# A change to a kernel

A Trainium2 kernel in Tile for eight cores. Each change is traced through the code before it is run; then its result is given, and at the end why.

## The inputs

From the reference program:

~~~python
kernel_name = 'mk_vit_tower_d1_tok_img256_r4_304ad4'
~~~

The reference program's inputs, by name, type and shape, before any split over the cores:

~~~text
x: bfloat16 [4, 64, 64, 64]
L0_tok_conv1_w: bfloat16 [16, 64]
L0_tok_conv1_b: bfloat16 [16]
L0_tok_bn_gamma: bfloat16 [16]
L0_tok_bn_beta: bfloat16 [16]
L0_tok_bn_mean: bfloat16 [16]
L0_tok_bn_var: bfloat16 [16]
L0_tok_conv2_w: bfloat16 [9, 16]
L0_tok_conv2_b: bfloat16 [9]
L0_attn_Wq: bfloat16 [64, 64]
L0_attn_bq: bfloat16 [64]
L0_attn_Wk: bfloat16 [64, 64]
L0_attn_bk: bfloat16 [64]
L0_attn_Wv: bfloat16 [64, 64]
L0_attn_bv: bfloat16 [64]
L0_ffn_router_w: bfloat16 [32, 64]
L0_ffn_router_b: bfloat16 [32]
L0_ffn_W1: bfloat16 [32, 64, 16]
L0_ffn_b1: bfloat16 [32, 16]
L0_ffn_W2: bfloat16 [32, 16, 64]
L0_ffn_b2: bfloat16 [32, 64]
~~~

## The kernel

This version passes the check below.

~~~python
import numpy as np
import ml_dtypes
import concourse.bass as bass
from concourse import mybir
from concourse.libnrt import (
    PhysicalAddress,
    get_dma_mask_from_physical,
    logical_to_physical_core_id,
)
BF = mybir.dt.bfloat16
F32 = mybir.dt.float32
I32 = mybir.dt.int32
AF = mybir.ActivationFunctionType
OP = mybir.AluOpType
AX = mybir.AxisListType.X
ET = mybir.EngineType
BIG = 1e30
S4_LIMIT = (56.0 / 8.0) ** 4
G0_LIMIT = 14.0 ** 2
EPS = 1e-5
NP = 30
LAG = 2
def input_shard_spec():
    return {"x": (("core_a", "core_b"), None, None, None)}
def _consts():
    p = np.arange(128)
    ident = (p[:, None] == p[None, :]).astype(np.float32)
    def shift(d):
        m = np.zeros((128, 128), np.float32)
        for a in range(128):
            b = a + d
            if 0 <= b < 128 and a // 64 == b // 64:
                m[a, b] = 1.0
        return m
    expand = np.zeros((128, 512), np.float32)
    for e in range(32):
        expand[64 + e, e * 16:(e + 1) * 16] = -BIG
        expand[96 + e, e * 16:(e + 1) * 16] = 1.0
    later = np.zeros((128, 512 + 128), np.float32)
    for e in range(32):
        later[96 + e, (e + 1) * 16:512] = -BIG
        later[96 + e, 512 + e] = 1.0
        later[96 + e, 512 + e + 1:544] = -BIG
        later[64 + e, 512 + e] = -BIG
    c = np.concatenate([ident, shift(-1), shift(1), expand, later], axis=1)
    return c.astype(ml_dtypes.bfloat16)
def kernel(tc, ins, outs):
    nc = tc.nc
    out = outs[0]
    x = ins["x"]
    cf_d = nc.inline_tensor(np.tile(np.eye(32, dtype=np.float32), (1, 4)), name="cf32")
    cb_d = nc.inline_tensor(_consts(), name="cbf")
    stage = nc.dram_tensor("stage", [16 * 8 * 2 * 4096], BF)
    pools = [
        tc.tile_pool(name="sb", bufs=1),
        tc.tile_pool(name="wk", bufs=2),
        tc.tile_pool(name="ps", bufs=2, space=bass.MemoryType.PSUM),
    ]
    sb, wk, ps = [p.__enter__() for p in pools]
    def T(name, shape, dt=BF):
        return sb.tile(shape, dt, name=name)
    xC = T("xC", [64, 64, 64])
    xB = T("xB", [128, 16, 64])
    c1T = T("c1T", [64, 32])
    w2s = T("w2s", [9, 17])
    bn = T("bn", [32, 5])
    rp = T("rp", [32, 128], F32)
    cb = T("cb", [128, 1536])
    wqk = T("wqk", [64, 2, 64])
    bq = T("bq", [64, 1])
    wv = T("wv", [128, 64])
    bvb = T("bvb", [128, 64])
    rwT = T("rwT", [64, 32])
    rbb = T("rbb", [128, 32])
    W1x = T("W1x", [128, 640])
    b1b = T("b1b", [128, 512])
    W2s = T("W2s", [128, 5, 64])
    eps = T("eps", [128, 1], F32)
    junk = T("junk", [128, 512])
    c2w = T("c2w", [9, 4, 32])
    wdT = T("wdT", [128, 9, 68])
    ones = T("ones", [128, 1], F32)
    dum = T("dum", [128, 1], F32)
    mhalf = T("mhalf", [128, 4], F32)
    nc.vector.memset(bn[:, 0:1], 1.0)
    nc.vector.memset(bn[:, 1:2], 0.0)
    nc.vector.memset(bn[:, 2:3], 1.0)
    nc.gpsimd.memset(bn[:, 3:5], 0.0)
    nc.gpsimd.memset(W2s[:, 4, :], 0.0)
    nc.vector.memset(c1T[:], 0.0)
    nc.vector.memset(eps[:], EPS)
    nc.vector.memset(junk[:], 0.0)
    def bnv(i):
        return bn[0:16, i:i + 1]
    def bsrc(k):
        return ins["L0_tok_" + k].rearrange("(o z) -> o z", z=1)
    xf = x[0]
    nc.sync.dma_start(xC[:, 0:32, :], xf[:, 0:32, :])
    nc.scalar.dma_start(xC[:, 32:64, :], xf[:, 32:64, :])
    nc.gpsimd.dma_start(rp[:], cf_d[:, :])
    nc.gpsimd.dma_start(bnv(3), bsrc("conv1_b"))
    nc.sync.dma_start(c1T[:, 0:16], ins["L0_tok_conv1_w"].rearrange("o c -> c o"))
    nc.scalar.dma_start(bnv(0), bsrc("bn_var"))
    nc.gpsimd.dma_start(bnv(4), bsrc("bn_mean"))
    nc.sync.dma_start(bnv(1), bsrc("bn_gamma"))
    nc.scalar.dma_start(w2s[:, 0:16], ins["L0_tok_conv2_w"][:, :])
    nc.gpsimd.dma_start(bnv(2), bsrc("bn_beta"))
    pid = nc.sync.partition_id()
    half = nc.sync.snap(pid % 2)
    for a in range(2):
        nc.sync.dma_start(
            xB[a * 64:(a + 1) * 64, :, :],
            xf[bass.ds(half * 32 + a * 16, 16), :, :].rearrange("t h w -> h t w"),
        )
    nc.scalar.dma_start(w2s[:, 16:17], ins["L0_tok_conv2_b"].rearrange("(k z) -> k z", z=1))
    nc.gpsimd.dma_start(cb[:, 0:384], cb_d[:, 0:384])
    nc.sync.dma_start(wqk[:, 0, :], ins["L0_attn_Wq"][:, :])
    nc.sync.dma_start(wqk[:, 1, :], ins["L0_attn_Wk"][:, :])
    nc.gpsimd.dma_start(bq[:], ins["L0_attn_bq"].rearrange("(o z) -> o z", z=1))
    for z in range(2):
        nc.gpsimd.dma_start(wv[64 * z:64 * z + 64, :], ins["L0_attn_Wv"][:, :])
    nc.sync.dma_start(bvb[:], ins["L0_attn_bv"].rearrange("(z k) -> z k", z=1).to_broadcast([128, 64]))
    nc.sync.dma_start(rwT[:], ins["L0_ffn_router_w"].rearrange("e d -> d e"))
    nc.sync.dma_start(rbb[:], ins["L0_ffn_router_b"].rearrange("(z k) -> z k", z=1).to_broadcast([128, 32]))
    nc.sync.dma_start(cb[64:128, 384:1536], cb_d[64:128, 384:1536])
    nc.sync.dma_start(W1x[0:64, 0:512].rearrange("d (e h) -> d e h", h=16), ins["L0_ffn_W1"].rearrange("e d h -> d e h"))
    nc.sync.dma_start(b1b[96:128, :], ins["L0_ffn_b1"].rearrange("(z e) h -> z (e h)", z=1).to_broadcast([32, 512]))
    nc.sync.dma_start(W2s[:, 0:4, :], ins["L0_ffn_W2"].rearrange("(j e) h d -> (e h) j d", j=4))
    nc.sync.dma_start(W2s[0:32, 4, :], ins["L0_ffn_b2"][:, :])
    ident = cb[:, 0:128]
    sh_m = {-1: cb[:, 128:256], 0: cb[:, 0:128], 1: cb[:, 256:384]}
    nc.scalar.activation(dum[:], eps[:], AF.Sqrt)
    nc.gpsimd.memset(mhalf[:], -0.5)
    nc.vector.memset(c2w[:], 0.0)
    nc.vector.memset(wdT[:], 0.0)
    nc.vector.memset(ones[:], 1.0)
    nc.gpsimd.memset(W1x[0:64, 512:640], 0.0)
    def warm(n):
        j_ps = ps.tile([128, 512], F32, name="j_ps", tag="m")
        for _ in range(n):
            nc.tensor.matmul(j_ps[:], junk[:, 0:128], junk[:], start=True, stop=True)
    manual = tc.manual_schedule(engines={ET.PE, ET.Activation, ET.DVE})
    manual.__enter__()
    warm(7)
    sd = T("sd", [32, 1], F32)
    nc.scalar.activation(sd[:], bn[:, 0:1], AF.Sqrt, bias=eps[0:32])
    dmn = T("dmn", [32, 1], F32)
    nc.vector.tensor_tensor(dmn[:], bn[:, 3:4], bn[:, 4:5], OP.subtract)
    sb2 = T("sb2", [32, 2], F32)
    nc.vector.reciprocal(sd[:], sd[:])
    nc.vector.tensor_tensor(sb2[:, 0:1], bn[:, 1:2], sd[:], OP.mult)
    nc.vector.scalar_tensor_tensor(sb2[:, 1:2], dmn[:], sb2[:, 0:1], bn[:, 2:3], OP.mult, OP.add)
    sbp = ps.tile([128, 2], F32, name="sbp", tag="m")
    nc.tensor.matmul(sbp[:], rp[:], sb2[:], start=True, stop=True)
    sbr = T("sbr", [128, 2], F32)
    nc.vector.tensor_copy(sbr[:], sbp[:])
    y_sb = T("y_sb", [128, 16, 2, 64])
    for hh in range(2):
        y_ps = ps.tile([128, 16, 32], F32, name="y_ps", tag="o")
        for g in range(4):
            nc.tensor.matmul(
                y_ps[32 * g:32 * g + 32].rearrange("p w h -> p (w h)"),
                c1T[:],
                xC[:, hh * 32:hh * 32 + 32, 16 * g:16 * g + 16].rearrange("c h w -> c w h"),
                start=True, stop=True, tile_position=(0, 32 * g),
            )
        nc.scalar.activation(
            y_sb[:, :, 0, hh * 32:hh * 32 + 32], y_ps[:],
            AF.Relu, bias=sbr[:, 1:2], scale=sbr[:, 0:1],
        )
        nc.vector.tensor_copy(y_sb[:, :, 1, hh * 32:hh * 32 + 32], y_sb[:, :, 0, hh * 32:hh * 32 + 32])
    nc.vector.tensor_copy(
        c2w[:, :, 0:17], w2s[:].rearrange("k (g o) -> k g o", g=1).to_broadcast([9, 4, 17]))
    w_ps = ps.tile([128, 16], BF, name="w_ps", tag="m")
    nc.tensor.transpose(w_ps[:, 0:9], c2w[:].rearrange("k g o -> k (g o)"), ident[0:9, 0:9])
    c2T = T("c2T", [128, 9])
    nc.vector.tensor_copy(c2T[:], w_ps[:, 0:9])
    wd_ps = [ps.tile([128, 2, 512], F32, name="wd_ps", tag="S") for _ in range(2)]
    for wl in range(16):
        for g in range(4):
            nc.tensor.matmul(
                wd_ps[g // 2][:, g % 2, wl * 9:wl * 9 + 9],
                y_sb[32 * g:32 * g + 17, wl, :, :].rearrange("p a h -> p (a h)"),
                c2T[32 * g:32 * g + 17, :],
                start=True, stop=True, tile_position=(32 * g, 0),
            )
    wdT4 = wdT[:].rearrange("p (i j) w -> p j i w", j=3)
    for gp in range(2):
        src = wd_ps[gp][:, :, 0:144].rearrange("p g (w i j) -> p j i g w", i=3, j=3)
        for j in range(3):
            s0 = 2 + 32 * gp + j - 1
            args = (wdT4[:, j, :, s0:s0 + 32].rearrange("p i (g w) -> p i g w", w=16), src[:, j])
            if (j + gp) % 2:
                nc.scalar.copy(*args)
            else:
                nc.vector.tensor_copy(*args)
    wdS = T("wdS", [128, 2, 204])
    for q, i in enumerate((0, 2)):
        sh_ps = ps.tile([128, 204], F32, name="sh_ps", tag="m")
        nc.tensor.matmul(sh_ps[:], sh_m[i - 1], wdT[:, 3 * i:3 * i + 3, :].rearrange("p a w -> p (a w)"), start=True, stop=True)
        nc.scalar.copy(wdS[:, q, :], sh_ps[:])
    def wslice(i, j):
        if i == 1:
            return wdT[:, 3 + j:4 + j, 2:66]
        return wdS[:, i // 2, j * 68 + 2:j * 68 + 66].rearrange("p (a w) -> p a w", a=1)
    wT = T("wT", [64, 2, 2, 64])
    AA = T("AA", [128, 128])
    AT = T("AT", [64, 64])
    g08 = T("g08", [128, 1], F32)
    nrm = T("nrm", [64, 2], F32)
    fli = T("fli", [1, 1], I32)
    def weights():
        tq = ps.tile([64, 2, 64], BF, name="tq", tag="m")
        for z in range(2):
            nc.tensor.transpose(tq[:, z, :], wqk[:, z, :], ident[0:64, 0:64])
        for z in range(2):
            nc.scalar.copy(wT[:, :, z, :], tq[:])
        wq2 = wT[:, 0, :, :].rearrange("p a d -> p (a d)")
        wk2 = wT[:, 1, :, :].rearrange("p a d -> p (a d)")
        a_ps = ps.tile([128, 260], F32, name="a_ps", tag="m")
        nc.tensor.matmul(a_ps[:, 0:128], wq2, wk2, start=True, stop=True)
        nc.tensor.matmul(a_ps[:, 192:193], wk2, bq[:], start=True, stop=True)
        nc.tensor.matmul(a_ps[0:64, 128:192], wT[:, 1, 0, :], wT[:, 0, 0, :], start=True, stop=True)
        nc.scalar.copy(AA[:], a_ps[:, 0:128])
        nc.scalar.activation(g08[:], a_ps[:, 192:193], AF.Copy, scale=0.125)
        nc.scalar.copy(AT[:], a_ps[0:64, 128:192])
        n_ps = ps.tile([64, 64], F32, name="n_ps", tag="m")
        nc.tensor.matmul(n_ps[:], AT[:], AT[:], start=True, stop=True)
        nsq = T("nsq", [64, 64], F32)
        nc.scalar.activation(nsq[:], n_ps[:], AF.Square, accum_out=nrm[:, 0:1])
        nc.scalar.activation(nrm[:, 1:2], g08[0:64], AF.Square, scale=8.0)
        f_ps = ps.tile([1, 2], F32, name="f_ps", tag="m")
        nc.tensor.matmul(f_ps[:], ones[0:64], nrm[:], start=True, stop=True)
        return f_ps
    def flags(f_ps):
        flf = T("flf", [1, 2], F32)
        nc.vector.tensor_scalar(flf[:, 0:1], f_ps[:, 0:1], S4_LIMIT, None, OP.is_gt)
        nc.vector.tensor_scalar(flf[:, 1:2], f_ps[:, 1:2], G0_LIMIT, None, OP.is_gt)
        nc.vector.tensor_tensor(fli[:], flf[:, 0:1], flf[:, 1:2], OP.max)
    xh = T("xh", [128, 16, 64])
    xr = T("xr", [128, 16, 64])
    cc_cm = tc.collective(
        replica_groups=[list(range(8))],
        shared_outs=[xr[:], stage[:]],
        sems=6,
    )
    cc = cc_cm.__enter__()
    def route(arm, r):
        node = arm.node_id_4 & 1
        base = arm.logical - arm.logical % 8
        ph = logical_to_physical_core_id(base + r, node, trn_type="TRN2")
        pa = PhysicalAddress.from_phys(ph)
        return pa, get_dma_mask_from_physical(arm.pa.phys, ph)
    def send(hf):
        sl = slice(hf * 8, hf * 8 + 8)
        for arm in tc.SwitchCoreId([ET.Pool], n=256):
            pa, mask = route(arm, (arm.logical % 8) ^ 1)
            cc.remote_dma(
                xr[:, sl, :], xh[:, sl, :], remote_sem=cc.sems[hf],
                pid=pa.pnc, routing_id=pa.rid, dma_engine_mask=mask,
            )
    def recv(hf):
        sl = slice(hf * 8, hf * 8 + 8)
        for arm in tc.SwitchCoreId([ET.Pool], n=256):
            pa, mask = route(arm, (arm.logical % 8) ^ 1)
            cc.wait_inc(cc.sems[hf], bin(mask).count("1"), acquire=[xr[:, sl, :]])
    CH = [(0, 4), (4, 4), (8, 4), (12, 4)]
    outv = out.rearrange("b (k a t h) w -> (b k a) t (h w)", k=2, a=2, t=16)
    y_all = T("y_all", [128, 16, 64])
    def gather(c):
        t0, nt = CH[c]
        tsl = slice(t0, t0 + nt)
        st = stage[t0 * 65536:(t0 + nt) * 65536].rearrange("(r a t h w) -> r a t h w", r=8, a=2, t=nt, w=64)
        for arm in tc.SwitchCoreId([ET.Pool, ET.SP], n=256):
            r = arm.logical % 8
            if r == 0:
                inc = 0
                for q in range(1, 8):
                    node = arm.node_id_4 & 1
                    base = arm.logical - arm.logical % 8
                    pq = logical_to_physical_core_id(base + q, node, trn_type="TRN2")
                    inc += bin(get_dma_mask_from_physical(pq, arm.pa.phys)).count("1")
                for a in range(2):
                    nc.sync.dma_start(
                        outv[a, tsl, :].rearrange("t (h w) -> h t w", w=64),
                        y_all[64 * a:64 * a + 64, tsl, :],
                    )
                cc.wait_inc(cc.sems[2 + c], inc, acquire=[stage[t0 * 65536:(t0 + nt) * 65536]])
                nc.sync.dma_start(
                    outv[2:16, tsl, :].rearrange("r t e -> r (t e)"),
                    st[1:8].rearrange("r a t h w -> (r a) (t h w)"),
                )
            else:
                pa, mask = route(arm, 0)
                cc.remote_dma(
                    st[r].rearrange("a t h w -> a h t w"),
                    y_all[:, tsl, :], remote_sem=cc.sems[2 + c],
                    pid=pa.pnc, routing_id=pa.rid, dma_engine_mask=mask,
                )
    hres = T("hres", [128, 16, 64], F32)
    xT = T("xT", [128, 16, 128])
    Va = T("Va", [128, 32, 65])
    G = T("G", [128, 16, 128])
    osb = T("osb", [128, 16, 65], F32)
    nc.gpsimd.memset(Va[:, :, 64:65], 1.0)
    nc.gpsimd.memset(osb[:], 0.0)
    def bc(ap, n, m=64):
        return ap.rearrange("p (t z) -> p t z", z=1).to_broadcast([128, n, m])
    def transposes(src, hf, base, act):
        k0 = base // 2 + 4 * hf
        tp = ps.tile([128, 4, 128], BF, name="tp", tag="m")
        for k in range(4):
            s = 8 * hf + 2 * k
            nc.tensor.transpose(tp[:, k, :], src[:, s:s + 2, :].rearrange("p t d -> p (t d)"), ident)
        if act:
            nc.scalar.copy(xT[:, k0:k0 + 2, :], tp[:, 0:2, :])
            nc.vector.tensor_copy(xT[:, k0 + 2:k0 + 4, :], tp[:, 2:4, :])
        else:
            nc.vector.tensor_copy(xT[:, k0:k0 + 4, :], tp[:])
    def values(hf, base):
        k0 = base // 2 + 4 * hf
        vp = [ps.tile([128, 4, 64], F32, name="vp", tag="m") for _ in range(2)]
        for k in range(4):
            for r in range(2):
                rs = slice(64 * r, 64 * r + 64)
                nc.tensor.matmul(vp[r][:, k, :], xT[rs, k0 + k, :], wv[rs, :], start=True, stop=True, tile_position=(64 * r, 0))
        Vv = Va[:, 2 * k0:2 * k0 + 8, 0:64].rearrange("p (k r) d -> p r k d", r=2)
        for r in range(2):
            nc.vector.tensor_tensor(
                Vv[:, r], vp[r][:],
                bvb[:].rearrange("p (a d) -> p a d", a=1).to_broadcast([128, 4, 64]), OP.add)
    def queries(hf, c, act):
        gp = [ps.tile([128, 2, 128], F32, name="gp", tag="m") for _ in range(2)]
        t0 = 8 * hf + 4 * c
        Gv = G[:, t0:t0 + 4, :].rearrange("p (k r) q -> p r k q", r=2)
        k0 = t0 // 2
        for r in range(2):
            rs = slice(64 * r, 64 * r + 64)
            nc.tensor.matmul(
                gp[r][:].rearrange("p k q -> p (k q)"), AA[rs, :],
                xT[rs, k0:k0 + 2, :].rearrange("p k q -> p (k q)"), start=True, stop=True, tile_position=(64 * r, 0))
        for r in range(2):
            args = (Gv[:, r], gp[r][:])
            if act and r == 0:
                nc.scalar.activation(*args, AF.Identity, bias=g08[:], scale=0.125)
            else:
                nc.vector.tensor_scalar(*args, 0.125, g08[:], OP.mult, OP.add)
    ORDER = [(1, 1), (1, 0), (0, 1), (0, 0), (2, 1), (2, 0), (1, 2), (0, 2), (2, 2)]
    POOL = ((1, 2), (2, 2))
    def products(hf, which, prs):
        t0 = hf * 8
        for i, j in ORDER:
            if ((i, j) in POOL) != which:
                continue
            pr = prs[(i, j)] = wk.tile([128, 8, 64], BF, name="pr", bufs=18)
            eng = nc.gpsimd if which else nc.vector
            eng.tensor_tensor(pr[:], xB[:, t0:t0 + 8, :], wslice(i, j).to_broadcast([128, 8, 64]), OP.mult)
            yield
    def accumulate(prs):
        h_ps = ps.tile([128, 8, 64], F32, name="h_ps", tag="o")
        for n, (i, j) in enumerate(ORDER):
            lo, hi = (0, 64) if j == 1 else ((0, 63) if j == 0 else (1, 64))
            ol = lo - (j - 1)
            nc.tensor.matmul(
                h_ps[:, :, ol:ol + hi - lo], sh_m[1 - i], prs[(i, j)][:, :, lo:hi],
                start=(n == 0), stop=(n == 8), skip_group_check=True,
            )
        return h_ps
    def centre(h_ps, n):
        nmu = wk.tile([128, n], F32, name="nmu")
        nc.vector.tensor_reduce(nmu[:], h_ps, AX, OP.add)
        nc.vector.tensor_scalar(nmu[:], nmu[:], -1.0 / 64, None, OP.mult)
        xc = wk.tile([128, n, 64], BF, name="xc")
        nc.vector.tensor_tensor(xc[:], h_ps, bc(nmu[:], n), OP.add)
        return xc
    P = {}
    o_t = {}
    def qk(c, u):
        t0, nt = CH[c]
        m = 4 // nt
        s = ps.tile([128, 2, 512], F32, name="s", tag="S")
        for k in range(m):
            for r in range(2):
                rs = slice(64 * r, 64 * r + 64)
                nc.tensor.matmul(
                    s[:, r, k * 512 // m:(k + 1) * 512 // m], xT[rs, u * m + k, :],
                    G[rs, t0:t0 + nt, :].rearrange("p t q -> p (t q)"), start=True, stop=True, tile_position=(64 * r, 0))
        p = wk.tile([128, 2, 512], BF, name="p", bufs=NP)
        nc.scalar.activation(p[:], s[:], AF.Exp)
        P[(c, u)] = p
    def pv(c, u):
        t0, nt = CH[c]
        m = 4 // nt
        if u == 0:
            o_t[c] = [ps.tile([128, nt, 65], F32, name="o_ps", tag="o") for _ in range(2)]
        p = P.pop((c, u))
        for k in range(m):
            for z in range(2):
                for t in range(nt):
                    for r in range(2):
                        rs = slice(64 * r, 64 * r + 64)
                        q0 = (k * nt + t) * 128
                        nc.tensor.matmul(
                            o_t[c][r][:, t, :], p[rs, z, q0:q0 + 128], Va[rs, 2 * (u * m + k) + z, :],
                            start=(u == 0 and k == 0 and z == 0 and t == 0), stop=(u * m + k == 15 and z == 1),
                            tile_position=(64 * r, 0), skip_group_check=True)
    def bias1():
        nc.gpsimd.tensor_copy(W1x[64:96, 0:512], cb[64:96, 384:896])
        nc.gpsimd.tensor_copy(W1x[64:128, 512:640], cb[64:128, 1408:1536])
        nc.gpsimd.tensor_tensor(W1x[96:128, 0:512], b1b[96:128, :], cb[96:128, 384:896], OP.mult)
        nc.gpsimd.tensor_tensor(W1x[96:128, 0:512], W1x[96:128, 0:512], cb[96:128, 896:1408], OP.add)
    def ffn(c, last):
        t0, nt = CH[c]
        tsl = slice(t0, t0 + nt)
        o = osb[:, tsl, :]
        for r in range(2):
            nc.vector.tensor_tensor(o, o, o_t[c][r][:], OP.add)
        li = wk.tile([128, nt], F32, name="li")
        nc.vector.reciprocal(li[:], o[:, :, 64])
        h2 = wk.tile([128, nt, 64], F32, name="h2")
        nmu = wk.tile([128, nt], F32, name="nmu2")
        for t in range(nt):
            nc.vector.scalar_tensor_tensor(
                h2[:, t, :], o[:, t, 0:64], li[:, t:t + 1], hres[:, t0 + t, :], OP.mult, OP.add, accum_out=nmu[:, t:t + 1])
        nc.vector.tensor_scalar(nmu[:], nmu[:], -1.0 / 64, None, OP.mult)
        xc = wk.tile([128, nt, 64], BF, name="xc2")
        nc.vector.tensor_tensor(xc[:], h2[:], bc(nmu[:], nt), OP.add)
        sq = wk.tile([128, nt, 64], F32, name="sq2")
        var = wk.tile([128, nt], F32, name="var2")
        std = wk.tile([128, nt], F32, name="std")
        rs = wk.tile([128, nt], F32, name="rs2")
        if not last:
            yield
        X2 = wk.tile([128, nt, 128], BF, name="X2")
        tp = ps.tile([64, nt, 128], BF, name="tp2", tag="m")
        for t in range(nt):
            nc.tensor.transpose(tp[:, t, :], xc[:, t, :], ident)
        if last:
            nc.scalar.activation(sq[:], xc[:], AF.Square)
            nc.vector.tensor_reduce(var[:], sq[:], AX, OP.add)
            nc.scalar.copy(X2[0:64], tp[:])
            nc.scalar.activation(std[:], var[:], AF.Sqrt, bias=eps[:], scale=1.0 / 64)
        else:
            nc.gpsimd.tensor_tensor(sq[:], xc[:], xc[:], OP.mult)
            nc.vector.tensor_copy(X2[0:64], tp[:])
            yield
            nc.vector.tensor_reduce(var[:], sq[:], AX, OP.add)
            nc.gpsimd.tensor_scalar(var[:], var[:], 1.0 / 64, EPS, OP.mult, OP.add)
            nc.gpsimd.tensor_tensor(rs[:], var[:], mhalf[:, 0:nt], OP.pow)
            yield
            yield
            nc.vector.tensor_tensor(std[:], var[:], rs[:], OP.mult)
        lg = wk.tile([128, nt, 32], F32, name="lg")
        nc.vector.tensor_tensor(
            lg[:], rbb[:].rearrange("p (t z) -> p t z", t=1).to_broadcast([128, nt, 32]), bc(std[:], nt, 32), OP.mult)
        lp = ps.tile([128, nt, 32], F32, name="lp", tag="m")
        for t in range(nt):
            nc.tensor.matmul(lp[:, t, :], X2[0:64, t, :], rwT[:], start=True, stop=True)
        nc.vector.tensor_tensor(lg[:], lp[:], lg[:], OP.add)
        if last:
            nc.vector.reciprocal(rs[:], std[:])
        mx = wk.tile([128, nt], F32, name="mxl")
        nc.vector.tensor_reduce(mx[:], lg[:], AX, OP.max)
        oh = wk.tile([128, nt, 2, 32], BF, name="oh")
        nc.vector.tensor_tensor(oh[:, :, 0, :], lg[:], bc(mx[:], nt, 32), OP.is_lt)
        for t in range(nt):
            nc.vector.tensor_scalar(oh[:, t, 1, :], lg[:, t, :], mx[:, t:t + 1], std[:, t:t + 1], OP.is_ge, OP.mult)
        if not last:
            yield
            yield
        tpo = ps.tile([64, nt, 128], BF, name="tpo", tag="m")
        for t in range(nt):
            nc.tensor.transpose(tpo[:, t, :], oh[:, t, :, :].rearrange("p a e -> p (a e)"), ident)
        if last:
            hn = nt // 2
            nc.scalar.copy(X2[64:128, 0:hn], tpo[:, 0:hn])
            nc.vector.tensor_copy(X2[64:128, hn:nt], tpo[:, hn:nt])
        else:
            nc.vector.tensor_copy(X2[64:128], tpo[:])
        hid = wk.tile([128, 5, nt * 128], BF, name="hid")
        for j in range(5):
            if not last:
                yield
            hp = ps.tile([128, nt * 128], F32, name="hp", tag="m")
            nc.tensor.matmul(hp[:], W1x[:, j * 128:(j + 1) * 128], X2[:].rearrange("p t q -> p (t q)"), start=True, stop=True)
            if last and j % 2 == 0:
                nc.scalar.activation(hid[:, j, :], hp[:], AF.Relu)
            else:
                nc.vector.tensor_scalar(hid[:, j, :], hp[:], 0.0, None, OP.max)
        if not last:
            yield
            yield
        op = ps.tile([128, nt, 64], F32, name="op", tag="m")
        for t in range(nt):
            for j in range(5):
                nc.tensor.matmul(op[:, t, :], hid[:, j, t * 128:(t + 1) * 128], W2s[:, j, :], start=(j == 0), stop=(j == 4), skip_group_check=True)
        if not last:
            yield
        yo = wk.tile([128, nt, 64], F32, name="yo")
        for t in range(nt):
            nc.vector.scalar_tensor_tensor(yo[:, t, :], op[:, t, :], rs[:, t:t + 1], h2[:, t, :], OP.mult, OP.add)
        nc.vector.tensor_tensor(y_all[:, tsl, :], yo[:], h2[:], OP.max)
        gather(c)
    pr0, pr1 = {}, {}
    for _ in products(0, True, pr0):
        pass
    for _ in products(1, True, pr1):
        pass
    for _ in products(0, False, pr0):
        pass
    f_ps = weights()
    warm(1)
    p1 = products(1, False, pr1)
    h0 = accumulate(pr0)
    next(p1)
    xc = centre(h0[:], 8)
    sq = wk.tile([128, 8, 64], F32, name="sq")
    nc.scalar.activation(sq[:], xc[:], AF.Square)
    next(p1)
    var = wk.tile([128, 8], F32, name="var")
    nc.vector.tensor_reduce(var[:], sq[:], AX, OP.add)
    nc.scalar.activation(var[:], var[:], AF.Sqrt, bias=eps[:], scale=1.0 / 64)
    nc.scalar.activation(dum[:], eps[:], AF.Exp)
    nc.vector.reciprocal(var[:], var[:])
    nc.vector.tensor_tensor(xh[:, 0:8, :], xc[:], bc(var[:], 8), OP.mult)
    send(0)
    transposes(xh, 0, 0, True)
    queries(0, 0, True)
    queries(0, 1, True)
    nc.scalar.copy(hres[:, 0:8, :], h0[:])
    def head1():
        for _ in p1:
            pass
        h1 = accumulate(pr1)
        yield
        xc = centre(h1[:], 8)
        nc.vector.tensor_copy(hres[:, 8:16, :], h1[:])
        sq = wk.tile([128, 8, 64], F32, name="sq")
        nc.gpsimd.tensor_tensor(sq[:], xc[:], xc[:], OP.mult)
        var = wk.tile([128, 8], F32, name="var")
        rs = wk.tile([128, 8], F32, name="rs")
        nc.vector.tensor_reduce(var[:], sq[:], AX, OP.add)
        for z in range(2):
            zs = slice(4 * z, 4 * z + 4)
            nc.gpsimd.tensor_scalar(var[:, zs], var[:, zs], 1.0 / 64, EPS, OP.mult, OP.add)
            nc.gpsimd.tensor_tensor(rs[:, zs], var[:, zs], mhalf[:], OP.pow)
            nc.vector.tensor_tensor(xh[:, 8 + 4 * z:12 + 4 * z, :], xc[:, zs, :], bc(rs[:, zs], 4), OP.mult)
        send(1)
        for _ in range(5):
            yield
        transposes(xh, 1, 0, False)
        yield
        queries(1, 0, False)
        queries(1, 1, False)
        flags(f_ps)
    def partner(hf):
        recv(hf)
        transposes(xr, hf, 16, False)
        yield
        values(hf, 16)
        yield
    side = []
    def run_side():
        for g in list(side):
            try:
                next(g)
            except StopIteration:
                side.remove(g)
    def nun(c):
        return 4 * CH[c][1]
    pend = [(c, u) for c in range(len(CH)) for u in range(nun(c))]
    born = {}
    def slot(n, c, u, npv):
        qk(c, u)
        born[(c, u)] = n
        for _ in range(npv):
            if pend and born.get(pend[0], n) <= n - LAG:
                drain()
    def drain():
        f = pend.pop(0)
        pv(*f)
        if f[1] == nun(f[0]) - 1:
            side.append(ffn(f[0], f[0] == len(CH) - 1))
    seq = [(0, k) for k in range(4)] + [(1, k) for k in range(4)]
    seq += [(0, k) for k in range(4, 8)] + [(1, k) for k in range(4, 8)]
    seq += [(0, k) for k in range(8, 16)] + [(1, k) for k in range(8, 16)]
    seq += [(c, u) for c in range(2, len(CH)) for u in range(nun(c))]
    side.append(head1())
    for n, (c, u) in enumerate(seq):
        slot(n, c, u, 0 if n < 12 else 2)
        if n == 7:
            while side:
                run_side()
            values(0, 0)
            values(1, 0)
            bias1()
        if n == 10:
            side.append(partner(0))
        if n == 12:
            side.append(partner(1))
        run_side()
    nc.scalar.activation(dum[:], eps[:], AF.Sqrt)
    while pend:
        drain()
    while side:
        run_side()
    manual.__exit__(None, None, None)
    cc_cm.__exit__(None, None, None)
    for p in reversed(pools):
        p.__exit__(None, None, None)
~~~

## The check

Each version is built for the chip and then run in the instruction-level simulator with its race detector on. The run must end, and the outputs must be finite and agree with the reference within bounds. A version can fail by a data race, a semaphore race, a deadlock, NaN or inf, wrong values, a read of memory that it has not written, or a refusal by the build. The simulator fills memory that was never written with NaN and refuses most reads of bytes that still belong to an earlier tile. Tile gives a tile its slot at its first write; tiles of one tag take their slots in the order in which the code first writes them, while other ready work may be reordered; a deadlock over slots is found when the kernel is built.

## Change 1, to the kernel above

~~~diff
--- before.py
+++ after.py
@@ -242,7 +242,7 @@
     cc_cm = tc.collective(
         replica_groups=[list(range(8))],
         shared_outs=[xr[:], stage[:]],
-        sems=6,
+        sems=7,
     )
     cc = cc_cm.__enter__()
     def route(arm, r):
@@ -264,7 +264,7 @@
         for arm in tc.SwitchCoreId([ET.Pool], n=256):
             pa, mask = route(arm, (arm.logical % 8) ^ 1)
             cc.wait_inc(cc.sems[hf], bin(mask).count("1"), acquire=[xr[:, sl, :]])
-    CH = [(0, 4), (4, 4), (8, 4), (12, 4)]
+    CH = [(0, 4), (4, 4), (8, 4), (12, 2), (14, 2)]
     outv = out.rearrange("b (k a t h) w -> (b k a) t (h w)", k=2, a=2, t=16)
     y_all = T("y_all", [128, 16, 64])
     def gather(c):
@@ -306,17 +306,6 @@
     nc.gpsimd.memset(osb[:], 0.0)
     def bc(ap, n, m=64):
         return ap.rearrange("p (t z) -> p t z", z=1).to_broadcast([128, n, m])
-    def transposes(src, hf, base, act):
-        k0 = base // 2 + 4 * hf
-        tp = ps.tile([128, 4, 128], BF, name="tp", tag="m")
-        for k in range(4):
-            s = 8 * hf + 2 * k
-            nc.tensor.transpose(tp[:, k, :], src[:, s:s + 2, :].rearrange("p t d -> p (t d)"), ident)
-        if act:
-            nc.scalar.copy(xT[:, k0:k0 + 2, :], tp[:, 0:2, :])
-            nc.vector.tensor_copy(xT[:, k0 + 2:k0 + 4, :], tp[:, 2:4, :])
-        else:
-            nc.vector.tensor_copy(xT[:, k0:k0 + 4, :], tp[:])
     def values(hf, base):
         k0 = base // 2 + 4 * hf
         vp = [ps.tile([128, 4, 64], F32, name="vp", tag="m") for _ in range(2)]
@@ -358,6 +347,10 @@
             yield
     def accumulate(prs):
         h_ps = ps.tile([128, 8, 64], F32, name="h_ps", tag="o")
+        for _ in accumulate_steps(prs, h_ps):
+            pass
+        return h_ps
+    def accumulate_steps(prs, h_ps):
         for n, (i, j) in enumerate(ORDER):
             lo, hi = (0, 64) if j == 1 else ((0, 63) if j == 0 else (1, 64))
             ol = lo - (j - 1)
@@ -365,7 +358,7 @@
                 h_ps[:, :, ol:ol + hi - lo], sh_m[1 - i], prs[(i, j)][:, :, lo:hi],
                 start=(n == 0), stop=(n == 8), skip_group_check=True,
             )
-        return h_ps
+            yield
     def centre(h_ps, n):
         nmu = wk.tile([128, n], F32, name="nmu")
         nc.vector.tensor_reduce(nmu[:], h_ps, AX, OP.add)
@@ -388,10 +381,10 @@
         p = wk.tile([128, 2, 512], BF, name="p", bufs=NP)
         nc.scalar.activation(p[:], s[:], AF.Exp)
         P[(c, u)] = p
-    def pv(c, u):
+    def pv(c, u, start, stop):
         t0, nt = CH[c]
         m = 4 // nt
-        if u == 0:
+        if start:
             o_t[c] = [ps.tile([128, nt, 65], F32, name="o_ps", tag="o") for _ in range(2)]
         p = P.pop((c, u))
         for k in range(m):
@@ -402,19 +395,22 @@
                         q0 = (k * nt + t) * 128
                         nc.tensor.matmul(
                             o_t[c][r][:, t, :], p[rs, z, q0:q0 + 128], Va[rs, 2 * (u * m + k) + z, :],
-                            start=(u == 0 and k == 0 and z == 0 and t == 0), stop=(u * m + k == 15 and z == 1),
+                            start=(start and k == 0 and z == 0 and t == 0), stop=(stop and k == m - 1 and z == 1),
                             tile_position=(64 * r, 0), skip_group_check=True)
     def bias1():
         nc.gpsimd.tensor_copy(W1x[64:96, 0:512], cb[64:96, 384:896])
         nc.gpsimd.tensor_copy(W1x[64:128, 512:640], cb[64:128, 1408:1536])
         nc.gpsimd.tensor_tensor(W1x[96:128, 0:512], b1b[96:128, :], cb[96:128, 384:896], OP.mult)
         nc.gpsimd.tensor_tensor(W1x[96:128, 0:512], W1x[96:128, 0:512], cb[96:128, 896:1408], OP.add)
+    def collect(c):
+        t0, nt = CH[c]
+        o = osb[:, t0:t0 + nt, :]
+        for r in range(2):
+            nc.vector.tensor_tensor(o, o, o_t[c][r][:], OP.add)
     def ffn(c, last):
         t0, nt = CH[c]
         tsl = slice(t0, t0 + nt)
         o = osb[:, tsl, :]
-        for r in range(2):
-            nc.vector.tensor_tensor(o, o, o_t[c][r][:], OP.add)
         li = wk.tile([128, nt], F32, name="li")
         nc.vector.reciprocal(li[:], o[:, :, 64])
         h2 = wk.tile([128, nt, 64], F32, name="h2")
@@ -430,6 +426,7 @@
         std = wk.tile([128, nt], F32, name="std")
         rs = wk.tile([128, nt], F32, name="rs2")
         if not last:
+            yield
             yield
         X2 = wk.tile([128, nt, 128], BF, name="X2")
         tp = ps.tile([64, nt, 128], BF, name="tp2", tag="m")
@@ -481,7 +478,10 @@
         for j in range(5):
             if not last:
                 yield
-            hp = ps.tile([128, nt * 128], F32, name="hp", tag="m")
+            if last:
+                hp = ps.tile([128, nt * 128], F32, name="hpl", tag="S")
+            else:
+                hp = ps.tile([128, nt * 128], F32, name="hp", tag="m")
             nc.tensor.matmul(hp[:], W1x[:, j * 128:(j + 1) * 128], X2[:].rearrange("p t q -> p (t q)"), start=True, stop=True)
             if last and j % 2 == 0:
                 nc.scalar.activation(hid[:, j, :], hp[:], AF.Relu)
@@ -508,38 +508,67 @@
         pass
     for _ in products(0, False, pr0):
         pass
-    f_ps = weights()
-    warm(1)
     p1 = products(1, False, pr1)
     h0 = accumulate(pr0)
+    warm(2)
+    f_ps = weights()
+    warm(6)
     next(p1)
-    xc = centre(h0[:], 8)
-    sq = wk.tile([128, 8, 64], F32, name="sq")
-    nc.scalar.activation(sq[:], xc[:], AF.Square)
-    next(p1)
-    var = wk.tile([128, 8], F32, name="var")
-    nc.vector.tensor_reduce(var[:], sq[:], AX, OP.add)
-    nc.scalar.activation(var[:], var[:], AF.Sqrt, bias=eps[:], scale=1.0 / 64)
+    sums = T("sums", [128, 2, 4], F32)
+    var0 = T("var0", [128, 2, 4], F32)
+    xc0 = T("xc0", [128, 2, 4, 64])
+    sq0 = T("sq0", [128, 2, 4, 64], F32)
+    for z in range(2):
+        nc.vector.tensor_reduce(sums[:, z], h0[:, 4 * z:4 * z + 4, :], AX, OP.add)
+    for z in range(2):
+        nc.vector.tensor_scalar(sums[:, z], sums[:, z], -1.0 / 64, None, OP.mult)
+    for z in range(2):
+        nc.vector.tensor_tensor(xc0[:, z], h0[:, 4 * z:4 * z + 4, :], bc(sums[:, z], 4), OP.add)
+        nc.scalar.activation(sq0[:, z], xc0[:, z], AF.Square)
+    for z in range(2):
+        nc.vector.tensor_reduce(var0[:, z], sq0[:, z], AX, OP.add)
+        nc.scalar.activation(var0[:, z], var0[:, z], AF.Sqrt, bias=eps[:], scale=1.0 / 64)
     nc.scalar.activation(dum[:], eps[:], AF.Exp)
-    nc.vector.reciprocal(var[:], var[:])
-    nc.vector.tensor_tensor(xh[:, 0:8, :], xc[:], bc(var[:], 8), OP.mult)
+    for z in range(2):
+        nc.vector.reciprocal(var0[:, z], var0[:, z])
+        nc.vector.tensor_tensor(xh[:, 4 * z:4 * z + 4, :], xc0[:, z], bc(var0[:, z], 4), OP.mult)
     send(0)
-    transposes(xh, 0, 0, True)
+    def keys(src, t0, base, act):
+        k0 = (base + t0) // 2
+        tp = ps.tile([128, 2, 128], BF, name="tp", tag="m")
+        for k in range(2):
+            nc.tensor.transpose(tp[:, k, :], src[:, t0 + 2 * k:t0 + 2 * k + 2, :].rearrange("p t d -> p (t d)"), ident)
+        if act:
+            nc.scalar.copy(xT[:, k0:k0 + 2, :], tp[:])
+        else:
+            nc.vector.tensor_copy(xT[:, k0:k0 + 2, :], tp[:])
+    keys(xh, 0, 0, False)
     queries(0, 0, True)
-    queries(0, 1, True)
-    nc.scalar.copy(hres[:, 0:8, :], h0[:])
+    keys(xh, 4, 0, True)
     def head1():
+        queries(0, 1, False)
+        next(p1)
+        yield
+        nc.vector.tensor_copy(hres[:, 0:8, :], h0[:])
         for _ in p1:
             pass
-        h1 = accumulate(pr1)
+        yield
+        values(0, 0)
+        yield
+        h1 = ps.tile([128, 8, 64], F32, name="h_ps", tag="o")
+        acc = accumulate_steps(pr1, h1)
+        for n in range(3):
+            for _ in range(3):
+                next(acc)
+            yield
         yield
         xc = centre(h1[:], 8)
-        nc.vector.tensor_copy(hres[:, 8:16, :], h1[:])
-        sq = wk.tile([128, 8, 64], F32, name="sq")
-        nc.gpsimd.tensor_tensor(sq[:], xc[:], xc[:], OP.mult)
+        sq = wk.tile([128, 8, 64], BF, name="sq")
+        nc.vector.tensor_tensor(sq[:], xc[:], xc[:], OP.mult)
         var = wk.tile([128, 8], F32, name="var")
         rs = wk.tile([128, 8], F32, name="rs")
         nc.vector.tensor_reduce(var[:], sq[:], AX, OP.add)
+        nc.vector.tensor_copy(hres[:, 8:16, :], h1[:])
         for z in range(2):
             zs = slice(4 * z, 4 * z + 4)
             nc.gpsimd.tensor_scalar(var[:, zs], var[:, zs], 1.0 / 64, EPS, OP.mult, OP.add)
@@ -548,17 +577,21 @@
         send(1)
         for _ in range(5):
             yield
-        transposes(xh, 1, 0, False)
+        for t0 in (8, 12):
+            keys(xh, t0, 0, False)
+            yield
+        values(1, 0)
         yield
         queries(1, 0, False)
+        yield
         queries(1, 1, False)
         flags(f_ps)
     def partner(hf):
         recv(hf)
-        transposes(xr, hf, 16, False)
-        yield
+        for t0 in (0, 4):
+            keys(xr, 8 * hf + t0, 16, False)
+            yield
         values(hf, 16)
-        yield
     side = []
     def run_side():
         for g in list(side):
@@ -569,39 +602,47 @@
     def nun(c):
         return 4 * CH[c][1]
     pend = [(c, u) for c in range(len(CH)) for u in range(nun(c))]
+    order = [(0, k) for k in range(4)] + [(1, k) for k in range(4)]
+    order += [(c, k) for c in (0, 1) for k in range(8, 12)]
+    order += [(0, k) for k in range(4, 8)] + [(0, k) for k in range(12, 16)]
+    rest1 = [(1, k) for k in range(4, 8)] + [(1, k) for k in range(12, 16)]
+    rest2 = [(2, k) for k in range(16)]
+    for a, b in zip(rest1, rest2):
+        order += [a, b]
+    order += rest2[8:] + [(c, u) for c in (3, 4) for u in range(nun(c))]
+    pvs = sorted(order, key=lambda f: f[0])
+    first = {}
+    lastu = {}
+    for f in pvs:
+        first.setdefault(f[0], f)
+        lastu[f[0]] = f
+    pend = list(pvs)
     born = {}
-    def slot(n, c, u, npv):
+    hold = [0]
+    def drain(n):
+        f = pend.pop(0)
+        pv(*f, f == first[f[0]], f == lastu[f[0]])
+        if f == lastu[f[0]]:
+            collect(f[0])
+            side.append(ffn(f[0], f[0] == len(CH) - 1))
+            hold[0] = n + 2
+    side.append(head1())
+    for n, (c, u) in enumerate(order):
         qk(c, u)
         born[(c, u)] = n
-        for _ in range(npv):
-            if pend and born.get(pend[0], n) <= n - LAG:
-                drain()
-    def drain():
-        f = pend.pop(0)
-        pv(*f)
-        if f[1] == nun(f[0]) - 1:
-            side.append(ffn(f[0], f[0] == len(CH) - 1))
-    seq = [(0, k) for k in range(4)] + [(1, k) for k in range(4)]
-    seq += [(0, k) for k in range(4, 8)] + [(1, k) for k in range(4, 8)]
-    seq += [(0, k) for k in range(8, 16)] + [(1, k) for k in range(8, 16)]
-    seq += [(c, u) for c in range(2, len(CH)) for u in range(nun(c))]
-    side.append(head1())
-    for n, (c, u) in enumerate(seq):
-        slot(n, c, u, 0 if n < 12 else 2)
-        if n == 7:
-            while side:
-                run_side()
-            values(0, 0)
-            values(1, 0)
-            bias1()
-        if n == 10:
+        for _ in range(0 if n < 12 else 2):
+            if pend and n >= hold[0] and born.get(pend[0], n) <= n - LAG:
+                drain(n)
+        if n == 4:
             side.append(partner(0))
         if n == 12:
+            bias1()
+        if n == 16:
             side.append(partner(1))
         run_side()
     nc.scalar.activation(dum[:], eps[:], AF.Sqrt)
     while pend:
-        drain()
+        drain(0)
     while side:
         run_side()
     manual.__exit__(None, None, None)
~~~

### Trace

1. The hunks in order.
 - `sems=7`; `CH` splits the last chunk into `(12, 2), (14, 2)`.
 - `transposes` is removed. `keys` replaces it, with a `tp` of two blocks, tag "m".
 - `accumulate` is driven by the generator `accumulate_steps`.
 - `pv` takes `start`/`stop`; `collect` takes over the `o_t` sums into `osb`.
 - `ffn` gains one yield, and its last instance puts `hpl` under tag "S".
 - `weights` moves after `accumulate(pr0)`, with more warm matmuls.
 - New tiles `sums`, `var0`, `xc0`, `sq0` run the first half in two parts.
 - `head1` now holds `queries(0, 1)`, the `hres` copies, `values`, and a bf16 `sq` on VectorE.
 - The driver has a new `order`, a sorted `pvs`, and `hold`.

2. Semaphores and stage. Chunk 4 uses `cc.sems[2 + c]` = sems[6], the seventh, so `sems=7` fits. The stage ranges are t0*65536 to (t0+nt)*65536. Chunk 3 takes 12 to 14 and chunk 4 takes 14 to 16 units, ending at 1048576, the size of `stage`. Each range holds 8*2*nt*4096 = 65536*nt elements, so the rearrange is exact. The partition dimension of the sends is unchanged.

3. Is `xT` written before each `qk` reads it? `order` has 8+8+8+16+8+16 = 64 entries. Slots 0-3 read columns 0-3, written by `keys(xh, 0, ...)` and `keys(xh, 4, ...)` before the loop. Slots 4-7 need `G[4:8]`, which `queries(0, 1, False)` writes in the side step of slot 0. Slots 8-11 read columns 8-11. `partner(0)` is appended at n=4, so columns 8-9 come at n=4 and 10-11 at n=5.

4. `head1` by slot: n=1 makes the hres copy and the remaining products; n=2 runs `values(0, 0)`; n=3, 4, 5 run three accumulating matmuls each, nine `next` calls for nine yields. n=6 is empty; n=7 runs centre through `send(1)`. After five yields, n=12 writes columns 4-5, n=13 columns 6-7, n=14 runs `values(1, 0)`, n=15 and n=16 the queries. Slot 16 reads column 4 and slot 18 column 6, both later. `partner(1)` writes 12-13 at n=16 and 14-15 at n=17; slot 20 is the first reader. (2,0) at slot 25 needs `G[8:12]` from n=15; chunk 3 at slot 48 needs n=16. Closed.

5. Values for `pv`. Drains start at n=12: (0,0),(0,1); n=14 takes (0,8), whose `Va` 16-23 came at n=6. At n=18 (0,4) reads `Va` 8-9, written at n=14. At n=22 (0,12) reads `Va` 24-25, written at n=18. (0,15) drains at n=25; `collect(0)` follows, and `hold` is 27. Chunk 1 runs from 27 to 40, chunk 2 from 42 to 49, chunk 3 from 51 to 57, chunk 4 from 59 on, with (4,6),(4,7) after the loop.

6. Accumulation flags. In `pv` the `t` groups of one `o_ps` tile are open at once in one bank, so here start goes only on the first matmul in each bank. `first` gives (c,0) for every chunk, and `start and k == 0 and z == 0 and t == 0` fires once for each `r`, in separate tiles. The other `t` columns find their bits clear and overwrite, as the Trainium skill's PSUM page describes for groups with disjoint columns. For nt=2, m=2: u=7, k=1 reads `xT` column 15 and `Va` 30 and 31; q0 ends at 384+128 = 512. The indices are exact.

7. Could the 2 "o" slots jam? `h1` is first written at n=3; one slot is free because the `y_ps` tiles are spent. `h0` is last read at n=1 and `h1` at n=7, before the `o_ps` pair of n=12. Each later pair (27, 42, 51, 59) starts after `collect` of the previous one (25, 40, 49, 57). No cycle.

8. The `p` slots: 30. At n=11 twelve are live, and at n=40 no more than about ten. Even a strict rotation fits: slot 55 reuses that of slot 25, (2,0), drained at 42.

9. Tag "m", 2 slots. `f_ps` is written by `weights()` and read by `flags` at n=16, while `queries` writes both `gp` tiles before reading either. Does three live tiles lock? The flag reads depend only on `f_ps`, and their result `fli` has no reader; as ready work they may go ahead of their place. The earlier kernel has the same three tiles around `queries(0, 0, True)`. The check states that a slot deadlock is found at build, and that kernel built, so the reads must have been movable there. The later textual place adds no new input to them. How the builder orders them is not printed, so a small risk remains.

10. Interleaved `ffn` instances with two `wk` slots. A non-last one has 15 yields: ffn(0) spans 25-40, ffn(1) 40-55, ffn(2) 49 to the first step after the loop, ffn(3) from 57. In that first pass ffn(2) finishes, ffn(3) takes step 8, then ffn(4) runs whole. Thus ffn(4) takes the slots ffn(2) freed, and at most two instances are live. `op` is held over one yield; each neighbour in between needs one "m" slot at a time.

11. That puts `gather(4)` before `gather(3)` on every core. Core 0 waits on sems[6], met by the chunk 4 sends, which need nothing from chunk 3. sems[5] is separate. No cross wait.

12. `recv(0)` at n=4 now precedes `send(1)` at n=7. Both partners issue `send(0)` first, which takes its data only from their own first half, so the Pool wait ends. `send(1)` writes `xr[:, 8:16]`; the keys of half 0 read `xr[:, 0:8]`. Disjoint.

13. New operands: `sums`, `var0`, `xc0`, `sq0` are each written before read, per z. Each VectorE operation has at most one PSUM input (`h0`, `o_t`), within the Trainium skill's PSUM rule. The bf16 `sq` is reduced into float32 `var`; its rounding of about 2^-9 per term averages out. `hpl` is 1 KiB in a 4 KiB slot, and five use the two slots in turn after the last Exp. PSUM stays at 4+2+2 = 8 banks, and SBUF grows by about 1 KiB.

14. Nothing found fails. The riskiest new access is `qk` at slot 8 on `xT` column 8, closed by `side.append(partner(0))` at n=4 and `recv(0)` ahead of its transposes. The remaining doubt is the `f_ps` slot. The forecast is a pass.

Verdict before the run: it passes the check (chance of passing: 83 in 100).

### Result

The version deadlocked.

~~~text
concourse.bass_interp.DeadlockException: Deadlock detected!
Tile vp_699 (needed by I-701, InstMatmult from kernel.py::315) is waiting for a slot of tag 'm' of pool 'ps' (bufs=2); all of that tag's slots are held by f_ps_361, vp_698.
If the tiles on a line above must be live at the same time, raise bufs= for their tag or give some of them another tag.
Core 0, ins I-702, InstMatmult from kernel.py::315 deadlocked waiting for instruction I-701, InstMatmult from kernel.py::315 to start in instruction I-702
Core 0, ins I-703, InstMatmult from kernel.py::315 deadlocked waiting for instruction I-702, InstMatmult from kernel.py::315 to start in instruction I-703
Core 0, ins I-706, InstMatmult from kernel.py::315 deadlocked waiting for instruction I-704, InstMatmult from kernels/tile_own_3
~~~

## Trying a fix

Tag "m" has two slots, held by f_ps_361 and vp_698, so vp_699 gets none. In `values` the matmuls alternate: k=0 writes `vp[0]`, then `vp[1]`, and `vp[0]` is finished only at k=3. Both tiles must therefore be live together on the in-order PE. Change 1 put `values(0, 0)` at n=2 of `head1`, but `flags(f_ps)`, the reader that frees `f_ps`, stayed at its end, n=16; the engines under `manual_schedule` do not pull it forward. The old driver ran `values` only after `head1` had ended. Step 9 suspected `queries`, where `gp[0]` can be read and freed before `gp[1]` is written. The repair tried here reads `f_ps` before the first `values`. Moving `flags` also clears `values(0, 16)` and `values(1, 0)`, without more PSUM, whose 8 banks are full.

~~~diff
--- before.py
+++ after.py
@@ -554,4 +554,5 @@
             pass
         yield
+        flags(f_ps)
         values(0, 0)
         yield
@@ -586,5 +587,4 @@
         yield
         queries(1, 1, False)
-        flags(f_ps)
     def partner(hf):
         recv(hf)
~~~

The two comparisons of `flags` need only `f_ps`, whose matmul precedes the loop, so they can run at n=2 and free its slot before `vp[1]` is written. Both `vp` tiles then fit in the two "m" slots, as do the later pairs at n=6, 14 and 18. No space is added and `fli` has no reader. The remaining risk is a fault hidden behind the deadlock, in the interleaved `ffn` instances or the earlier `recv(0)`; the recount finds none. Chance of passing: 86 in 100.

The patched version passed the check.

The run confirms that no deadlock over tag "m" remains and that no fault shows behind it; it does not test `values(0, 16)` or `values(1, 0)` apart, and the patched version was not run on a chip. The patch cures the fault. It only moves two flag comparisons and their `OP.max` ahead of `values(0, 0)` in the vector order, and keeps every part of the change.

## Why change 1 failed

A tile keeps its slot until its last access has run, so a reader that stands in the fixed order of its engine behind work that waits for that slot, directly or through other work, cannot free it. The slot count comes from `bufs=2` of the pool `ps`. The check's text says that a tile takes its slot at its first write, and the message shows `f_ps_361` still holding one while its readers in `flags` have not run. That the vector order is fixed here is a reading of `tc.manual_schedule(engines={ET.PE, ET.Activation, ET.DVE})`, which the deadlock bears out.

Before the change, the driver's `while side: run_side()` at n == 7 finished `head1`, and with it `flags`, before the first `values`.

On a chip. The build stops while the instructions are being ordered, so no program exists and nothing reaches a chip.

The trace in hindsight. Step 9 went wrong. It looked at the right tag and tile, but tested only `queries`, and closed on "that kernel built, so the reads must have been movable there". The passing kernel needs no movable reads: each `gp` tile gets one matmul, so its "three live tiles" need not be live together.

Step 4 had written both facts down: `values(0, 0)` at n=2 and the queries ending at n=16, where `flags` stands. Setting them beside the alternating writes in `values` and the `manual_schedule` line shows the jam. Step 9's "The later textual place adds no new input to them" looks at the wrong thing: the new place leaves `f_ps` alive across `values`. Step 10 counted "m" slots only among the `ffn` instances and their neighbours.

The recounted slot numbers of steps 3 to 5 hold. Step 12 reached a right end on a false ground: the `cc.wait_inc` in `recv` only declares that the semaphore will gain a count and holds no engine, so there is no "Pool wait" to end; the later reads of `xr[:, sl, :]` on that core wait for the count. In the same way, the wait of core 0 in step 11 belongs to the later DMA that reads `stage`.

To carry over. When a change moves work across the last read of a long-lived tile, list the tiles of its tag between first write and last read. On an engine whose order is fixed, as by `manual_schedule`, distinguish a pair written one after the other, which can pass through one slot, from a pair whose writes alternate, which needs two.
